# A change to a kernel

A Trainium2 kernel in raw Bass. Each change is traced through the code before it is run; then its result is given, and at the end why.

## The inputs

From the reference program:

~~~python
kernel_name = 'mk_gnn_resnorm_d4_gnn_r8_ff4a90'
~~~

The reference program's inputs, by name, type and shape:

~~~text
x: float32 [6250, 64]
src: int32 [206250]
dst: int32 [206250]
edge_attr_32: float32 [206250, 32]
edge_attr_64: float32 [206250, 64]
L0_gnn_Wq: float32 [64, 64]
L0_gnn_Wk: float32 [64, 64]
L0_gnn_Wv: float32 [64, 64]
L0_gnn_Wo: float32 [64, 64]
L1_gnn_W1n: float32 [64, 128]
L1_gnn_b1n: float32 [128]
L1_gnn_W2n: float32 [128, 64]
L1_gnn_b2n: float32 [64]
L1_gnn_W1e: float32 [32, 64]
L1_gnn_b1e: float32 [64]
L1_gnn_W2e: float32 [64, 64]
L1_gnn_b2e: float32 [64]
L1_gnn_res_w: float32 [1]
L1_gnn_dp_scale: float32 [1]
L1_gnn_gamma: float32 [64]
L1_gnn_beta: float32 [64]
L2_gnn_Wq: float32 [64, 64]
L2_gnn_Wk: float32 [64, 64]
L2_gnn_We: float32 [64, 64]
L2_gnn_Wv: float32 [64, 64]
L3_gnn_W1: float32 [64, 128]
L3_gnn_b1: float32 [128]
L3_gnn_W2: float32 [128, 64]
L3_gnn_b2: float32 [64]
~~~

## The kernel

This version passes the check below. Parts that the changes do not touch are left out, as marked.

~~~python
import concourse.bass as bass
from concourse import mybir
from contextlib import ExitStack
from types import SimpleNamespace
P = 128
GROUP = 8
CHUNK = 4
BIG = 1.0e30
SLOPE = 0.1
EPS = 1.0e-5
CHAIN2 = 4
def build_gnn(nc, x, src, dst, edge_attr_32, edge_attr_64,
              L0_gnn_Wq, L0_gnn_Wk, L0_gnn_Wv, L0_gnn_Wo,
              L1_gnn_W1n, L1_gnn_b1n, L1_gnn_W2n, L1_gnn_b2n, L1_gnn_W1e, L1_gnn_b1e,
              L1_gnn_W2e, L1_gnn_b2e, L1_gnn_res_w, L1_gnn_dp_scale, L1_gnn_gamma, L1_gnn_beta,
              L2_gnn_Wq, L2_gnn_Wk, L2_gnn_We, L2_gnn_Wv,
              L3_gnn_W1, L3_gnn_b1, L3_gnn_W2, L3_gnn_b2, out):
    f32, i32 = mybir.dt.float32, mybir.dt.int32
    ALU, ACT, AX = mybir.AluOpType, mybir.ActivationFunctionType, mybir.AxisListType.X
    N, D = x.shape
    E = src.shape[0]
    H = 4
    DH = D // H
    DE = edge_attr_32.shape[1]
    HID = L3_gnn_W1.shape[1]
    A = D + H
    TILES = -(-E // P)
    GROUPS = -(-TILES // GROUP)
    GROUPS += GROUPS % 2
    PAIRS = GROUPS // 2
    EG = GROUP * P
    LAST = GROUPS - 1
    TAIL_TILES = (E - LAST * EG) // P
    TAIL_ROWS = (E - LAST * EG) % P
    assert 0 < TAIL_TILES < GROUP and TAIL_ROWS
    CG = 7
    CHAINS = -(-GROUPS // CG)
    SG = CHAINS * CG
    LEN = CG * EG
    SP_ = H * CHAINS
    assert SP_ <= P
    NAT = -(-SG * GROUP // P)
    FULL = TILES - 1
    NODE_TILES = -(-(N + P) // P)
    NODE_TILES += -NODE_TILES % CHUNK
    CHUNKS = NODE_TILES // CHUNK
    NPAD = NODE_TILES * P
    NREM = N % P
    NFULL = N // P
    CD = CHUNK * D
    CP = CHUNK * P
    def dram(name, shape, dt=f32):
        return nc.dram_tensor(name, shape, dt, kind="Internal").ap()
# ... lines 54 to 66 left out
    with ctx:
        def sb(name, shape, dt=f32):
            return ctx.enter_context(nc.sbuf_tensor(name, shape, dt))
        def sem(name):
            return ctx.enter_context(nc.semaphore(name))
        def sems(prefix, names):
            return SimpleNamespace(**{n: sem(f"{prefix}_{n}") for n in names.split()})
        src_idx = sb("src_idx", [P, NAT * P], i32)
# ... lines 75 to 78 left out
        ident = sb("ident", [P, P])
# ... lines 80 to 84 left out
        w_2n = sb("w_2n", [HID, D])
        w_1e = sb("w_1e", [P, P // DE, 2 * D])
        w_2e = sb("w_2e", [P, D])
        w_nat = sb("w_nat", [D, 4 * D])
        w_2 = sb("w_2", [D, 3 * D])
        w_e = sb("w_e", [P, 2 * D])
        w_g1 = sb("w_g1", [D, HID])
        w_g2 = sb("w_g2", [HID, D])
        b_1n = sb("b_1n", [HID, 1])
        b_1e = sb("b_1e", [P, 1])
        b_g1 = sb("b_g1", [HID, 1])
        b_2n = sb("b_2n", [1, D])
        b_2e = sb("b_2e", [1, D])
        b_g2 = sb("b_g2", [P, D])
        gamma = sb("gamma", [P, D])
        beta = sb("beta", [P, D])
        gains = sb("gains", [P, 2])
        gain = sb("gain", [P, 1])
        index = sb("index", [P, 2, GROUP], i32)
        rows = sb("rows", [P, 2, GROUP, 2 * D])
        window = sb("window", [P, 2, GROUP, D])
        onehot = sb("onehot", [P, 2, GROUP, P])
        onehot_t = sb("onehot_t", [P, 2, GROUP, P])
        message = sb("message", [P, 2, GROUP, A])
        product = sb("product", [P, 2, GROUP, D])
        score = sb("score", [P, 2, H * GROUP])
        score_t = sb("score_t", [H * GROUP, 2, P])
        edge_in = sb("edge_in", [P, 2, GROUP, D])
        edge_t = sb("edge_t", [P, 2, 4, P])
        hidden_t = onehot_t
        big = sb("big", [P, 3 * (LEN + 2)])
        line_s = big[0:SP_, 0:LEN]
        line_d = big[0:SP_, LEN:2 * LEN + 2]
        line_r = big[0:SP_, 2 * LEN + 2:3 * LEN + 4]
        chain_cols = sb("chain_cols", [P, 8])
        chain_rows = sb("chain_rows", [1, 4, P])
        bank = [ctx.enter_context(nc.psum_tensor(f"bank{i}", [P, 2, 512], f32)) for i in range(4)]
        def banks(n, k=1):
            return bank[n // 2][:, n % 2, :] if k == 1 else bank[n // 2][:].rearrange("p a b -> p (a b)")
        block = ctx.enter_context(nc.Block())
        def gathers(name):
            return [sem(f"{name}_gathered{u}") for u in range(2)]
        filled = sem("filled")
        consts = sem("consts")
# ... lines 129 to 159 left out
        A0 = sems("scores", "index onehot onehot_ps onehot_t expanded product score score_ps score_t")
        A0.gathered, A0.window = gathers("scores"), [sem(f"scores_window{u}") for u in range(2)]
        A0.spilled, A0.stored = [sem(f"scores_v_out{u}") for u in range(2)], [sem(f"scores_out{u}") for u in range(2)]
# ... lines 163 to 165 left out
        B0.gathered, B0.edge = gathers("gated"), [sem(f"gated_edge{u}") for u in range(2)]
        C0 = sems("attend", "index onehot onehot_ps onehot_t expanded edge_ps edge_t edge_mm chain weights "
                            "message reduced added")
        C0.gathered, C0.window = gathers("attend"), [sem(f"attend_window{u}") for u in range(2)]
        C0.edge = [sem(f"attend_edge{u}") for u in range(2)]
        G0 = sems("gin_a", "index onehot reduced added")
        G0.gathered = gathers("gin_a")
        G1 = sems("gin_b", "index onehot reduced added")
        G1.gathered = gathers("gin_b")
        NATW = NAT * P
# ... lines 176 to 184 left out
        W = NODE_TILES * D
# ... lines 186 to 193 left out
        chunk_m = big[:, at + 3 * CP + 3 * CD:at + 3 * CP + 4 * CD].rearrange("p (t f) -> p t f", f=D)
# ... lines 195 to 197 left out
        stage_a = big[:, at + CD:at + CD + CP]
        assert at + CD + CP <= 3 * (LEN + 2)
        chunk_x = banks(0)[0:D, :]
        chunk_a = banks(1)[:, 0:CHUNK * A].rearrange("p (t f) -> p t f", f=A)
        chunk_u = banks(4)[:, :]
        chunk_v = banks(5)[:, 0:CD].rearrange("p (t f) -> p t f", f=D)
        def chunk_w(t):
            return bank[1][:, t // 2, (t % 2) * 3 * D:(t % 2 + 1) * 3 * D]
        def tiles(i):
            return bass.ds(i * CHUNK, CHUNK)
        def loop_pairs(eng, body):
            body(0, True, False)
            with eng.Fori(1, PAIRS - 1) as i:
                body(i, False, False)
            body(PAIRS - 1, False, True)
        def loop_chunks(eng, body):
            body(0, True)
            with eng.Fori(1, CHUNKS) as i:
                body(i, False)
        def heads(ap):
            return ap.rearrange("p t (h d) -> p t h d", h=H)
        def blocks_of(v):
            c = FULL // P
            yield (slice(0, P), slice(0, c), slice(0, P)), v[0:c * P * P].rearrange("(c p e) -> p c e", p=P, e=P)
            yield (slice(0, FULL - c * P), c, slice(0, P)), v[c * P * P:FULL * P].rearrange("(p e) -> p e", e=P)
            yield (slice(FULL - c * P, FULL - c * P + 1), c, slice(0, E - FULL * P)), v[FULL * P:E].rearrange("(p e) -> p e", p=1)
        def row_of(v):
            return v.rearrange("(a n) -> a n", a=1)
# ... lines 226 to 242 left out
        WEIGHTS_IN = 16 * len(weight_loads)
        GRAPH_IN = 16 * 6
        assert NFULL % CHUNK == 0
        NODES_IN = 16 * (NFULL // CHUNK + 1)
        LINES_OUT = 16 * (3 + SG - GROUPS)
        def store_tables(sp, K, parts):
            with sp.Fori(0, CHUNKS) as i:
                sp.wait_ge(K.proj, parts * (i + 1))
                if parts == 2:
                    sp.dma_start(kv_table.rearrange("(t p) f -> p t f", p=P)[:, tiles(i), :],
                                 chunk_p[:, :, 0:2 * D]).then_inc(K.table, 16)
                    sp.dma_start(q_table.rearrange("(t p) f -> p t f", p=P)[:, tiles(i), :],
                                 chunk_p[:, :, 2 * D:3 * D]).then_inc(K.table, 16)
                else:
                    sp.dma_start(xt_table.rearrange("(t p) f -> p t f", p=P)[:, tiles(i), :],
                                 chunk_p[:, :, 0:D]).then_inc(K.table, 16)
        def load_edges(sp, C, edges, g, u, first, tail):
            to = edge_in[:, u, :, :].rearrange("p k f -> p (k f)")[:, 0:GROUP * edges.shape[1]].rearrange(
                "p (k f) -> p k f", k=GROUP)
            if not first:
                sp.wait_ge(C.edge_ps, g - 1)
            if not tail:
                sp.dma_start(to, edges[bass.ds(g * EG, EG), :].rearrange("(k p) f -> p k f", p=P)).then_inc(C.edge[u], 16)
            else:
                at = LAST * EG
                sp.dma_start(to[:, 0:TAIL_TILES, :], edges[at:at + TAIL_TILES * P, :].rearrange(
                    "(k p) f -> p k f", p=P)).then_inc(C.edge[u], 16)
                sp.dma_start(to[0:TAIL_ROWS, TAIL_TILES, :], edges[at + TAIL_TILES * P:E, :]).then_inc(C.edge[u], 16)
        def edge_landed(i, tail):
            return 16 * (PAIRS - 1) + 32 if tail else 16 * (i + 1)
        def load_windows(sp, C, regs, edges):
            if C is A0:
                sp.wait_ge(K0.table, 32 * CHUNKS)
            else:
                sp.wait_ge(K2.table, 32 * CHUNKS)
            def body(i, first, last):
                for u in range(2):
                    g = 2 * i + u
                    if edges is not None:
                        load_edges(sp, C, edges, g, u, first, last and u == 1)
                    if not first:
                        sp.wait_ge(C.expanded, g - 1)
                        sp.nop()
                    sp.load(regs, starts[0:1, bass.ds(g * GROUP, GROUP)])
                    for k in range(GROUP):
                        at = sp.snap(regs[k], min_val=0, max_val=N - 1)
                        sp.dma_start(window[:, u, k, :], q_table[bass.ds(at, P), :]).then_inc(C.window[u], 16)
            loop_pairs(sp, body)
        def line_views(h):
            on = slice(h * CHAINS, (h + 1) * CHAINS)
            return (line_s[on, :].rearrange("c (g n) -> c g n", g=CG),
                    s_edges.rearrange("(c g) (h k) e -> h c g (k e)", g=CG, h=H)[h],
                    line_d[on, :],
                    line_r[on, 0:LEN].rearrange("c (g n) -> c g n", g=CG),
                    p_edges.rearrange("(c g) (h k) e -> h c g (k e)", g=CG, h=H)[h])
# ... lines 298 to 311 left out
        def values_dma(sp):
            for u in range(2):
                sp.wait_ge(A0.spilled[u], 16 * PAIRS)
            sp.wait_ge(probs_out, 16 * H)
            def body(i, first, last):
                for u in range(2):
                    g = 2 * i + u
                    if not first:
                        sp.wait_ge(A1.message, g - 1)
                    sp.dma_start(edge_in[:, u, :, :].rearrange("p k f -> p (k f)"),
                                 v_edges[bass.ds(g, 1)].rearrange("a p n -> (a p) n")).then_inc(A1.edge[u], 16)
                    sp.dma_start(score_t[:, u, :], p_edges[bass.ds(g, 1)].rearrange("a r e -> (a r) e")).then_inc(A1.probs[u], 16)
            loop_pairs(sp, body)
        def gated_dma(sp):
            loop_pairs(sp, lambda i, first, last: [
                load_edges(sp, B0, edge_attr_32, 2 * i + u, u, first, last and u == 1) for u in range(2)])
        def gathered_rows(u, width):
            return rows[:, u, :, :].rearrange("p k f -> p (k f)")[:, 0:GROUP * width].rearrange("p (k f) -> p k f", k=GROUP)
        def gather(pool, C, table, width, users):
            def body(i, first, last):
                for u in range(2):
                    g = 2 * i + u
                    if not first:
                        for s, n in users:
                            if isinstance(s, list):
                                pool.wait_ge(s[u], n * i)
                            else:
                                pool.wait_ge(s, n * (g - 1))
                    nc.gpsimd.tensor_copy(index[:, u, :], src_idx[:, bass.ds(g * GROUP, GROUP)]).then_inc(C.index, 1)
                    pool.wait_ge(C.index, g + 1)
                    pool.wait_ge(consts, 4)
                    for k in range(GROUP):
                        pool.indirect_dma_start(gathered_rows(u, width)[:, k, :], None, table,
                                                bass.IndirectOffsetOnAxis(index[:, u, k:k + 1], 0)
                                                ).then_inc(C.gathered[u], 16)
            loop_pairs(pool, body)
        def landed(i):
            return 16 * GROUP * (i + 1)
        def stage_nodes(act, K, i, first):
            if not first:
                act.wait_ge(K.xt_ps, i)
            nc.scalar.copy(stage_x, nodes[:, tiles(i), :]).then_inc(K.staged, 1)
        def stage_sums(act, O, i, first, width):
            if not first:
                act.wait_ge(O.acc_ps, i)
            nc.scalar.copy(stage_a[0:width, :], acc[0:width, bass.ds(i * CP, CP)]).then_inc(O.staged, 1)
        def stage_act(act, O, C, width):
            act.wait_ge(C.added, GROUP * GROUPS)
            loop_chunks(act, lambda i, first: stage_sums(act, O, i, first, width))
        def square_root(act, n):
            act.wait_ge(variance, n)
            nc.scalar.activation(stats[:, 1, :], stats[:, 1, :], ACT.Sqrt).then_inc(root, 1)
        def copy_projections(act, K, parts):
            def body(i, first):
                stage_nodes(act, K, i, first)
                act.wait_ge(K.xt_ps, i + 1)
                nc.scalar.copy(chunk_t, chunk_x).then_inc(K.xt, 1)
                act.wait_ge(K.proj_ps, i + 1)
                if not first:
                    act.wait_ge(K.table, 16 * parts * i)
                nc.scalar.copy(chunk_p[:, 0:2, :], bank[1][:, 0, 0:6 * D].rearrange("p (t f) -> p t f", t=2)).then_inc(K.proj, 1)
                nc.scalar.copy(chunk_p[:, 2:4, :], bank[1][:, 1, 0:6 * D].rearrange("p (t f) -> p t f", t=2)).then_inc(K.proj, 1)
            loop_chunks(act, body)
        def scores_act(act):
            def body(i, first, last):
                for u in range(2):
                    g = 2 * i + u
                    act.wait_ge(A0.onehot_ps, g + 1)
                    if not first:
                        act.wait_ge(A0.expanded, g - 1)
                    nc.scalar.copy(onehot_t[:, u, :, :], bank[u][:].rearrange("p a (k j) -> p (a k) j", j=P)
                                   ).then_inc(A0.onehot_t, 1)
                    act.wait_ge(A0.gathered[u], landed(i))
                    act.dma_start(v_edges[bass.ds(g, 1)].rearrange("a p (k f) -> (a p) k f", k=GROUP),
                                  rows[:, u, :, D:2 * D]).then_inc(A0.spilled[u], 16)
                    act.wait_ge(A0.score_ps, g + 1)
                    if not first:
                        act.wait_ge(A0.stored[u], 16 * i)
                    nc.scalar.mul(score_t[:, u, :], bank[3][0:H * GROUP, u, 0:P], DH ** -0.5).then_inc(A0.score_t, 1)
                    act.wait_ge(A0.score_t, g + 1)
                    act.dma_start(s_edges[bass.ds(g, 1)].rearrange("a r e -> (a r) e"), score_t[:, u, :]
                                  ).then_inc(A0.stored[u], 16)
            loop_pairs(act, body)
        def mixed_act(act):
            act.wait_ge(A1.added, GROUP * GROUPS)
            def body(i, first):
                stage_sums(act, O0, i, first, A)
                act.wait_ge(O0.mixed_ps, i + 1)
                if not first:
                    act.wait_ge(O0.proj_ps, i)
                nc.scalar.copy(chunk_t, chunk_x).then_inc(O0.mixed_t, 1)
            loop_chunks(act, body)
        def mlp_act(act):
            act.wait_ge(normed, 1)
            def body(i, first):
                stage_nodes(act, K1, i, first)
                act.wait_ge(K1.xt_ps, i + 1)
                nc.scalar.copy(chunk_t, chunk_x).then_inc(K1.xt, 1)
                act.wait_ge(K1.hid_ps, i + 1)
                if not first:
                    act.wait_ge(K1.leaky, i)
                nc.scalar.activation(chunk_h, chunk_u, ACT.Identity, bias=b_1n[:, 0:1]).then_inc(K1.hid, 1)
                act.wait_ge(K1.proj_ps, i + 1)
                if not first:
                    act.wait_ge(K1.table, 16 * i)
                nc.scalar.copy(chunk_p[:, :, 0:D], chunk_v).then_inc(K1.proj, 1)
            loop_chunks(act, body)
        def gated_act(act):
            def body(i, first, last):
                for u in range(2):
                    g = 2 * i + u
                    act.wait_ge(B0.edge_ps, g + 1)
                    if not first:
                        act.wait_ge(B0.hid_ps, g - 1)
                    nc.scalar.copy(edge_t[:, u, 0:2, :], bank[2][:, 0, 0:2 * P].rearrange("p (m e) -> p m e", m=2)
                                   ).then_inc(B0.edge_t, 1)
                    act.wait_ge(B0.hid_ps, g + 1)
                    if not first:
                        act.wait_ge(B0.edge_mm, g - 1)
                    hid = bank[1][:].rearrange("p a (k e) -> p (a k) e", e=P)
                    nc.scalar.activation(hidden_t[0:D, u, :, :], hid[0:D], ACT.Identity, bias=b_1e[0:D, 0:1]
                                         ).then_inc(B0.hid, 1)
                    nc.scalar.activation(hidden_t[D:P, u, :, :], hid[D:P], ACT.Relu, bias=b_1e[D:P, 0:1]
                                         ).then_inc(B0.hid, 1)
            loop_pairs(act, body)
        def attend_act(act):
            def body(i, first, last):
                for u in range(2):
                    g = 2 * i + u
                    act.wait_ge(C0.onehot_ps, g + 1)
                    if not first:
                        act.wait_ge(C0.expanded, g - 1)
                        act.wait_ge(C0.edge_mm, g - 1)
                    nc.scalar.copy(onehot_t[:, u, :, :], bank[1][:].rearrange("p a (k j) -> p (a k) j", j=P)
                                   ).then_inc(C0.onehot_t, 1)
                    act.wait_ge(C0.edge_ps, g + 1)
                    nc.scalar.copy(edge_t[:, u, :, :], bank[3][:, 0, :].rearrange("p (m e) -> p m e", m=4)
                                   ).then_inc(C0.edge_t, 1)
                    act.wait_ge(C0.chain, CHAIN2 * (g + 1))
                    if not first:
                        act.wait_ge(C0.reduced, g - 1)
                    nc.scalar.activation(message[:, u, :, D:A], score[:, u, :].rearrange("p (k h) -> p k h", h=H),
                                         ACT.Exp, scale=DH ** -0.5).then_inc(C0.weights, 1)
            loop_pairs(act, body)
        def gin_act(act):
            act.wait_ge(G0.added, GROUP * GROUPS)
            def body(i, first):
                stage_nodes(act, M3, i, first)
                act.wait_ge(M3.hid_ps, i + 1)
                nc.scalar.activation(chunk_h, chunk_u, ACT.Relu, bias=b_g1[:, 0:1]).then_inc(M3.hid, 1)
                act.wait_ge(M3.proj_ps, i + 1)
                nc.scalar.copy(mix[:, tiles(i), :], chunk_v).then_inc(M3.proj, 1)
            loop_chunks(act, body)
        def turn_nodes(pe, i, K):
            pe.wait_ge(K.staged, i + 1)
            pe.wait_ge(consts, 4)
            for t in range(CHUNK):
                last = nc.tensor.transpose(chunk_x[:, t * P:(t + 1) * P],
                                           stage_x[:, t, :], ident[:])
            last.then_inc(K.xt_ps, 1)
        def project(pe, K, w):
            def body(i, first):
                if not first:
                    pe.wait_ge(K.xt, i)
                turn_nodes(pe, i, K)
                pe.wait_ge(K.xt, i + 1)
                if not first:
                    pe.wait_ge(K.proj, 2 * i)
                for t in range(CHUNK):
                    last = nc.tensor.matmul(chunk_w(t), chunk_t[:, t * P:(t + 1) * P], w[:], start=True, stop=True)
                last.then_inc(K.proj_ps, 1)
            loop_chunks(pe, body)
        def expand(C, u, to):
            for k in range(GROUP):
                last = nc.tensor.matmul(to[:, k * D:(k + 1) * D], onehot_t[:, u, k, :], window[:, u, k, :],
                                        start=True, stop=True)
            last.then_inc(C.expanded, 1)
        def turn_onehots(C, u, to):
            for k in range(GROUP):
                last = nc.tensor.transpose(to[:, k // 4, k % 4 * P:(k % 4 + 1) * P], onehot[:, u, k, :], ident[:])
            last.then_inc(C.onehot_ps, 1)
        def reduce(C, u, to, width, of):
            for k in range(GROUP):
                last = nc.tensor.matmul(to[0:width, k // 4, k % 4 * P:(k % 4 + 1) * P], of(k), onehot[:, u, k, :],
                                        start=True, stop=True)
            last.then_inc(C.reduced, 1)
        def scores_pe(pe):
            pe.wait_ge(K0.proj, 2 * CHUNKS)
            def body(i, first, last):
                for u in range(2):
                    g = 2 * i + u
                    pe.wait_ge(A0.onehot, g + 1)
                    if not first:
                        pe.wait_ge(A0.onehot_t, g - 1)
                    pe.wait_ge(consts, 4)
                    turn_onehots(A0, u, bank[u])
                    pe.wait_ge(A0.onehot_t, g + 1)
                    pe.wait_ge(A0.window[u], landed(i))
                    if not first:
                        pe.wait_ge(A0.product, g - 1)
                    expand(A0, u, bank[2][:, u, :])
                    pe.wait_ge(A0.score, g + 1)
                    if not first:
                        pe.wait_ge(A0.score_t, g - 1)
                    pe.wait_ge(consts, 4)
                    nc.tensor.transpose(bank[3][0:H * GROUP, u, 0:P], score[:, u, :], ident[:]).then_inc(A0.score_ps, 1)
            loop_pairs(pe, body)
        def chains_pe(pe):
            for n in range(2):
                pe.wait_ge(chains_dve, 2 * n + 1)
                for m in range(2):
                    last = nc.tensor.transpose(banks(0)[0:1, m * P:m * P + SP_], chain_cols[0:SP_, 4 * n + m:4 * n + m + 1],
                                               ident[0:SP_, 0:SP_])
                last.then_inc(chains_ps, 1)
                pe.wait_ge(chains_dve, 2 * n + 2)
                nc.tensor.transpose(banks(1)[0:SP_, 0:1], chain_rows[0:1, 2, n:n + SP_],
                                    ident[0:1, 0:1]).then_inc(chains_ps, 1)
        def values_pe(pe):
            def body(i, first, last):
                for u in range(2):
                    g = 2 * i + u
                    pe.wait_ge(A1.probs[u], 16 * (i + 1))
                    if not first:
                        pe.wait_ge(A1.message, g - 1)
                    pe.wait_ge(consts, 4)
                    nc.tensor.transpose(bank[3][:, u, 0:H * GROUP], score_t[:, u, :], ident[0:H * GROUP, 0:H * GROUP]
                                        ).then_inc(A1.weights_ps, 1)
                    pe.wait_ge(A1.message, g + 1)
                    if not first:
                        pe.wait_ge(A1.added, GROUP * (g - 1))
                    reduce(A1, u, bank[u], A, lambda k: message[:, u, k, :])
            loop_pairs(pe, body)
        def turn_sums(pe, O, C, width):
            def body(i, first):
                if not first:
                    pe.wait_ge(O.mixed if O is O2 else O.added, i)
                turn_chunk_sums(pe, i, O, width)
            loop_chunks(pe, body)
        def turn_chunk_sums(pe, i, O, width):
            pe.wait_ge(O.staged, i + 1)
            pe.wait_ge(consts, 4)
            for t in range(CHUNK):
                last = nc.tensor.transpose(chunk_a[:, t, 0:width], stage_a[0:width, t * P:(t + 1) * P],
                                           ident[0:width, 0:width])
            last.then_inc(O.acc_ps, 1)
        def mix_out_pe(pe):
            def body(i, first):
                if not first:
                    pe.wait_ge(O0.mixed, i)
                turn_chunk_sums(pe, i, O0, A)
                pe.wait_ge(O0.mixed, i + 1)
                if not first:
                    pe.wait_ge(O0.mixed_t, i)
                pe.wait_ge(consts, 4)
                for t in range(CHUNK):
                    last = nc.tensor.transpose(chunk_x[:, t * P:(t + 1) * P], chunk_m[:, t, :], ident[:])
                last.then_inc(O0.mixed_ps, 1)
                pe.wait_ge(O0.mixed_t, i + 1)
                if not first:
                    pe.wait_ge(O0.added, i)
                for t in range(CHUNK):
                    last = nc.tensor.matmul(chunk_v[:, t, :], chunk_t[:, t * P:(t + 1) * P], w_o[:], start=True, stop=True)
                last.then_inc(O0.proj_ps, 1)
            loop_chunks(pe, body)
        def mlp_pe(pe):
            pe.wait_ge(normed, 1)
            def body(i, first):
                if not first:
                    pe.wait_ge(K1.xt, i)
                turn_nodes(pe, i, K1)
                pe.wait_ge(K1.xt, i + 1)
                if not first:
                    pe.wait_ge(K1.hid, i)
                nc.tensor.matmul(chunk_u, w_1n[:], chunk_t, start=True, stop=True).then_inc(K1.hid_ps, 1)
                pe.wait_ge(K1.leaky, i + 1)
                if not first:
                    pe.wait_ge(K1.proj, i)
                for t in range(CHUNK):
                    nc.tensor.matmul(chunk_v[:, t, :], chunk_l[:, t * P:(t + 1) * P], w_2n[:], start=True, stop=False)
                    last = nc.tensor.matmul(chunk_v[:, t, :], ones[:], b_2n[:], start=False, stop=True)
                last.then_inc(K1.proj_ps, 1)
            loop_chunks(pe, body)
        def gated_pe(pe):
            pe.wait_ge(w_scaled, 2)
            pe.wait_ge(K1.proj, CHUNKS)
            def body(i, first, last_pair):
                for u in range(2):
                    g = 2 * i + u
                    pe.wait_ge(B0.edge[u], edge_landed(i, last_pair and u == 1))
                    if not (first and u == 0):
                        pe.wait_ge(B0.edge_t, g)
                    flat = edge_in[:, u, :, :].rearrange("p k f -> p (k f)")
                    for m in range(2):
                        last = nc.tensor.transpose(bank[2][:, 0, m * P:(m + 1) * P], flat[:, m * P:(m + 1) * P], ident[:])
                    last.then_inc(B0.edge_ps, 1)
                    if not (first and u == 0):
                        reduce_last(pe, B0, g, 1 - u, bank[3 * (1 - u)], D, lambda k: message[:, 1 - u, k, 0:D], first)
                    pe.wait_ge(B0.edge_t, g + 1)
                    if not (first and u == 0):
                        pe.wait_ge(B0.hid, 2 * g)
                    for k in range(GROUP):
                        last = nc.tensor.matmul(bank[1][:, k // 4, k % 4 * P:(k % 4 + 1) * P], w_1e[:, k % (P // DE), :],
                                                edge_t[:, u, k * DE // P, :], start=True, stop=True)
                    last.then_inc(B0.hid_ps, 1)
                    pe.wait_ge(B0.hid, 2 * (g + 1))
                    if not (first and u == 0):
                        pe.wait_ge(B0.message, g)
                    for k in range(GROUP):
                        to = bank[2][:, 1, k * D:(k + 1) * D]
                        nc.tensor.matmul(to, hidden_t[:, u, k, :], w_2e[:], start=True, stop=False)
                        last = nc.tensor.matmul(to, ones[:], b_2e[:], start=False, stop=True)
                    last.then_inc(B0.edge_mm, 1)
            loop_pairs(pe, body)
            pe.wait_ge(B0.message, GROUPS)
            pe.wait_ge(B0.added, GROUP * (GROUPS - 2))
            reduce(B0, 1, bank[3], D, lambda k: message[:, 1, k, 0:D])
        def reduce_last(pe, C, g, v, to, width, of, no_wait):
            pe.wait_ge(C.message, g)
            if not no_wait:
                pe.wait_ge(C.added, GROUP * (g - 2) + 1)
            reduce(C, v, to, width, of)
        def attend_pe(pe):
            pe.wait_ge(K2.proj, 2 * CHUNKS)
            def body(i, first, last_pair):
                for u in range(2):
                    g = 2 * i + u
                    start = first and u == 0
                    pe.wait_ge(C0.onehot, g + 1)
                    if not start:
                        pe.wait_ge(C0.onehot_t, g)
                    turn_onehots(C0, u, bank[1])
                    pe.wait_ge(C0.edge[u], edge_landed(i, last_pair and u == 1))
                    if not start:
                        pe.wait_ge(C0.edge_t, g)
                    for m in range(4):
                        last = nc.tensor.transpose(bank[3][:, 0, m * P:(m + 1) * P],
                                                   edge_in[:, u, 2 * m:2 * m + 2, :].rearrange("p k f -> p (k f)"), ident[:])
                    last.then_inc(C0.edge_ps, 1)
                    if not start:
                        pe.wait_ge(C0.message, g)
                        if not (first and u == 1):
                            pe.wait_ge(C0.added, GROUP * (g - 1))
                        reduce(C0, 1 - u, bank[0], A, lambda k: message[:, 1 - u, k, :])
                    pe.wait_ge(C0.onehot_t, g + 1)
                    pe.wait_ge(C0.window[u], landed(i))
                    if not start:
                        pe.wait_ge(C0.chain, CHAIN2 * g)
                    expand(C0, u, bank[2][:, 0, :])
                    pe.wait_ge(C0.edge_t, g + 1)
                    for m in range(GROUP // 2):
                        last = nc.tensor.matmul(bank[2][:, 1, m * 2 * D:(m + 1) * 2 * D], edge_t[:, u, m, :], w_e[:],
                                                start=True, stop=True)
                    last.then_inc(C0.edge_mm, 1)
            loop_pairs(pe, body)
            pe.wait_ge(C0.message, GROUPS)
            pe.wait_ge(C0.added, GROUP * (GROUPS - 1))
            reduce(C0, 1, bank[0], A, lambda k: message[:, 1, k, :])
        def gin_pe(pe, G):
            def body(i, first, last):
                for u in range(2):
                    g = 2 * i + u
                    pe.wait_ge(G.onehot, g + 1)
                    pe.wait_ge(G.gathered[u], landed(i))
                    if not first:
                        pe.wait_ge(G.added, GROUP * (g - 1))
                    reduce(G, u, bank[u], D, lambda k: gathered_rows(u, D)[:, k, :])
            loop_pairs(pe, body)
        def gin_mid_pe(pe):
            def body(i, first):
                if not first:
                    pe.wait_ge(M3.sum, i)
                turn_nodes(pe, i, M3)
                pe.wait_ge(M3.sum, i + 1)
                if not first:
                    pe.wait_ge(M3.hid, i)
                nc.tensor.matmul(chunk_u, w_g1[:], chunk_t, start=True, stop=True).then_inc(M3.hid_ps, 1)
                pe.wait_ge(M3.hid, i + 1)
                if not first:
                    pe.wait_ge(M3.proj, i)
                for t in range(CHUNK):
                    last = nc.tensor.matmul(chunk_v[:, t, :], chunk_h[:, t * P:(t + 1) * P], w_g2[:], start=True, stop=True)
                last.then_inc(M3.proj_ps, 1)
            loop_chunks(pe, body)
        def clear_sums():
            nc.vector.memset(acc[:], 0.0).then_inc(zeroed, 1)
        roots = [0]
        def layer_norm(dve, v, link, signal):
# ... lines 699 to 711 left out
            else:
                link(last)
        def quotients(dve, O, i, first, to, eps):
            if not first:
                dve.wait_ge(O.mixed_ps if O is O0 else O.mixed, i)
            nc.vector.tensor_scalar_add(chunk_d, chunk_a[:, :, D:A], eps).then_inc(O.den, 1)
            dve.wait_ge(O.den, 2 * i + 1)
            nc.vector.reciprocal(chunk_d, chunk_d).then_inc(O.den, 1)
            dve.wait_ge(O.den, 2 * i + 2)
            nc.vector.tensor_tensor(heads(to), heads(chunk_a[:, :, 0:D]), chunk_d.unsqueeze(3).to_broadcast([P, CHUNK, H, DH]),
                                    ALU.mult).then_inc(O.mixed, 1)
        def one_hots(dve, C, g, u):
            nc.vector.tensor_tensor(onehot[:, u, :, :], iota[:].unsqueeze(1).to_broadcast([P, GROUP, P]),
                                    dst_rel[:, bass.ds(g * GROUP, GROUP)].unsqueeze(2).to_broadcast([P, GROUP, P]),
                                    ALU.is_equal).then_inc(C.onehot, 1)
        def add_sums(dve, C, g, ps, width, regs, first):
            dve.wait_ge(C.reduced, g + 1)
            dve.load(regs, starts[0:1, bass.ds(g * GROUP, GROUP)])
            for k in range(GROUP):
                at = dve.snap(regs[k], min_val=0, max_val=N - 1)
                if not (first and k == 0):
                    dve.wait_ge(C.added, g * GROUP + k)
                to = acc[0:width, bass.ds(at, P)]
                nc.vector.tensor_tensor(to, to, ps[0:width, k // 4, k % 4 * P:(k % 4 + 1) * P], ALU.add).then_inc(C.added, 1)
        def weighted(dve, u, values):
            return nc.vector.tensor_tensor(heads(message[:, u, :, 0:D]), heads(values),
                                           message[:, u, :, D:A].unsqueeze(3).to_broadcast([P, GROUP, H, DH]), ALU.mult)
        def scores_dve(dve):
            def body(i, first, last):
                for u in range(2):
                    g = 2 * i + u
                    if not first:
                        dve.wait_ge(A0.onehot_ps, g - 1)
                    one_hots(dve, A0, g, u)
                    dve.wait_ge(A0.expanded, g + 1)
                    dve.wait_ge(A0.gathered[u], landed(i))
                    if not first:
                        dve.wait_ge(A0.score, g - 1)
                    nc.vector.tensor_tensor(product[:, u, :, :], rows[:, u, :, 0:D],
                                            bank[2][:, u, :].rearrange("p (k f) -> p k f", k=GROUP), ALU.mult
                                            ).then_inc(A0.product, 1)
                    dve.wait_ge(A0.product, g + 1)
                    if not first:
                        dve.wait_ge(A0.score_ps, g - 1)
                    nc.vector.tensor_reduce(score[:, u, :].rearrange("p (h k) -> p k h", h=H),
                                            heads(product[:, u, :, :]), AX, ALU.add).then_inc(A0.score, 1)
            loop_pairs(dve, body)
        def maxima_dve(dve, link):
# ... lines 760 to 790 left out
            def body(i, first, last):
                for u in range(2):
                    g = 2 * i + u
                    if not first:
                        dve.wait_ge(A1.reduced, g - 1)
                    one_hots(dve, A1, g, u)
                    dve.wait_ge(A1.weights_ps, g + 1)
                    nc.vector.tensor_copy(message[:, u, :, D:A], bank[3][:, u, 0:H * GROUP].rearrange("p (h k) -> p k h", h=H)
                                          ).then_inc(A1.weights, 1)
                    dve.wait_ge(A1.weights, g + 1)
                    dve.wait_ge(A1.edge[u], 16 * (i + 1))
                    weighted(dve, u, edge_in[:, u, :, :]).then_inc(A1.message, 1)
                    if not (first and u == 0):
                        add_sums(dve, A1, g - 1, bank[1 - u], A, regs, first and u == 1)
            loop_pairs(dve, body)
            add_sums(dve, A1, GROUPS - 1, bank[1], A, regs, False)
        def gated_dve(dve, regs):
            dve.wait_ge(zeroed, 2)
            def body(i, first, last):
                for u in range(2):
                    g = 2 * i + u
                    if not first:
                        dve.wait_ge(B0.reduced, g - 1)
                    one_hots(dve, B0, g, u)
                    if not (first and u == 0):
                        add_sums(dve, B0, g - 1, bank[3 * (1 - u)], D, regs, first and u == 1)
                    dve.wait_ge(B0.edge_mm, g + 1)
                    dve.wait_ge(B0.gathered[u], landed(i))
                    nc.vector.tensor_tensor(message[:, u, :, 0:D], gathered_rows(u, D),
                                            bank[2][:, 1, :].rearrange("p (k f) -> p k f", k=GROUP), ALU.mult
                                            ).then_inc(B0.message, 1)
            loop_pairs(dve, body)
            add_sums(dve, B0, GROUPS - 1, bank[3], D, regs, False)
        def attend_dve(dve, regs):
            dve.wait_ge(zeroed, 3)
            def body(i, first, last):
                for u in range(2):
                    g = 2 * i + u
                    if not first:
                        dve.wait_ge(C0.reduced, g - 1)
                    one_hots(dve, C0, g, u)
                    if not (first and u == 0):
                        add_sums(dve, C0, g - 1, bank[0], A, regs, first and u == 1)
                    dve.wait_ge(C0.expanded, g + 1)
                    dve.wait_ge(C0.gathered[u], landed(i))
                    qd = bank[2][:, 0, :].rearrange("p (k f) -> p k f", k=GROUP)
                    ee = bank[2][:, 1, :].rearrange("p (k f) -> p k f", k=GROUP)
                    nc.vector.tensor_tensor(product[:, u, :, :], rows[:, u, :, 0:D], qd, ALU.mult).then_inc(C0.chain, 1)
                    dve.wait_ge(C0.chain, CHAIN2 * g + 1)
                    dve.wait_ge(C0.edge_mm, g + 1)
                    nc.vector.tensor_tensor(product[:, u, :, :], product[:, u, :, :], ee, ALU.mult).then_inc(C0.chain, 1)
                    dve.wait_ge(C0.chain, CHAIN2 * g + 2)
                    if not first:
                        dve.wait_ge(C0.weights, g - 1)
                    nc.vector.tensor_reduce(score[:, u, :].rearrange("p (k h) -> p k h", h=H),
                                            heads(product[:, u, :, :]), AX, ALU.add).then_inc(C0.chain, 1)
                    dve.wait_ge(C0.chain, CHAIN2 * g + 3)
                    nc.vector.tensor_scalar(score[:, u, :], score[:, u, :], 5.0 * DH ** 0.5, -5.0 * DH ** 0.5,
                                            ALU.min, ALU.max).then_inc(C0.chain, 1)
                    dve.wait_ge(C0.weights, g + 1)
                    weighted(dve, u, rows[:, u, :, D:2 * D]).then_inc(C0.message, 1)
            loop_pairs(dve, body)
            add_sums(dve, C0, GROUPS - 1, bank[0], A, regs, False)
        def gin_dve(dve, G, regs):
            dve.wait_ge(zeroed, 4 if G is G0 else 5)
            def body(i, first, last):
                for u in range(2):
                    g = 2 * i + u
                    if not first:
                        dve.wait_ge(G.reduced, g - 1)
                    one_hots(dve, G, g, u)
                    if not (first and u == 0):
                        add_sums(dve, G, g - 1, bank[1 - u], D, regs, first and u == 1)
            loop_pairs(dve, body)
            add_sums(dve, G, GROUPS - 1, bank[1], D, regs, False)
        @block.sync
        def _(sp):
# ... lines 868 to 875 left out
            for to, v in weight_loads:
                sp.dma_start(to, v).then_inc(weights_in, 16)
            sp.wait_ge(graph_cast, 2)
            sp.dma_start(dst_line[0:1, 0:P], minus).then_inc(lines_out, 16)
            sp.dma_start(dst_line[0:1, P:P + NAT * P * P].rearrange("a (c p e) -> (a p) c e", p=P, e=P), flt_dst).then_inc(lines_out, 16)
            sp.dma_start(start_line.rearrange("c p -> p c"), start_i, allow_slow_non_contiguous=True).then_inc(lines_out, 16)
            for g in range(GROUPS, SG):
                sp.dma_start(s_edges[g], blank).then_inc(lines_out, 16)
# ... lines 884 to 903 left out
        @block.gpsimd
        def _(pool):
            nc.gpsimd.memset(ones[:], 1.0).then_inc(consts, 1)
            nc.gpsimd.memset(ident[:], 0.0).then_inc(consts, 1)
            nc.gpsimd.iota(iota[:], pattern=[[1, P]], base=0, channel_multiplier=0,
                           allow_small_or_imprecise_dtypes=True).then_inc(consts, 1)
            pool.wait_ge(consts, 3)
            nc.gpsimd.affine_select(out=ident[:], in_=ident[:], compare_op=ALU.not_equal, fill=1.0, base=0,
                                    pattern=[[-1, P]], channel_multiplier=1).then_inc(consts, 1)
            pool.wait_ge(graph_out, 2)
            pool.wait_ge(K0.table, 32 * CHUNKS)
            gather(pool, A0, kv_table, 2 * D, [(A0.product, 1), (A0.spilled, 16)])
            pool.wait_ge(K1.table, 16 * CHUNKS)
            gather(pool, B0, xt_table, D, [(B0.message, 1)])
            pool.wait_ge(K2.table, 32 * CHUNKS)
# ... lines 919 to 994 left out
            def link(ins):
                steps[0] += 1
                ins.then_inc(norm, 1)
                dve.wait_ge(norm, steps[0])
# ... lines 999 to 1023 left out
            def mixed(i, first):
                dve.wait_ge(O0.acc_ps, i + 1)
                quotients(dve, O0, i, first, chunk_m, 1e-9)
                dve.wait_ge(O0.proj_ps, i + 1)
                nc.vector.tensor_tensor(nodes[:, tiles(i), :], nodes[:, tiles(i), :], chunk_v, ALU.add).then_inc(O0.added, 1)
# ... lines 1029 to 1032 left out
            def leaky(i, first):
                dve.wait_ge(K1.hid, i + 1)
                if not first:
                    dve.wait_ge(K1.proj_ps, i)
                nc.vector.scalar_tensor_tensor(chunk_l, chunk_h, SLOPE, chunk_h, ALU.mult, ALU.max).then_inc(K1.leaky, 1)
            loop_chunks(dve, leaky)
            gated_dve(dve, regs)
            def gated_out(i, first):
                dve.wait_ge(O1.acc_ps, i + 1)
                nc.vector.scalar_tensor_tensor(mix[:, tiles(i), :], chunk_a[:, :, 0:D], gain[:, 0:1],
                                               nodes[:, tiles(i), :], ALU.mult, ALU.add).then_inc(O1.added, 1)
# ... lines 1044 to 1052 left out
            def attend_out(i, first):
                dve.wait_ge(O2.acc_ps, i + 1)
                quotients(dve, O2, i, first, mix[:, tiles(i), :], 1e-6)
# ... lines 1056 to 1061 left out
            def gin_sum(i, first):
                dve.wait_ge(M3.xt_ps, i + 1)
                if not first:
                    dve.wait_ge(M3.hid_ps, i)
                nc.vector.tensor_tensor(chunk_t, chunk_x, acc[0:D, bass.ds(i * CP, CP)], ALU.add).then_inc(M3.sum, 1)
# ... lines 1067 to 1070 left out
            def gin_out(i, first):
                dve.wait_ge(O3.acc_ps, i + 1)
                nc.vector.tensor_tensor(mix[:, tiles(i), :], mix[:, tiles(i), :], chunk_a[:, :, 0:D], ALU.add).then_inc(O3.added, 1)
# ... lines 1074 to 1078 left out
_INS = ["x", "src", "dst", "edge_attr_32", "edge_attr_64",
# ... lines 1080 to 1084 left out
def kernel(**inputs):
# ... lines 1086 to 1091 left out
    for name in _INS:
        a = _np.ascontiguousarray(inputs[name])
        arrays[f"in_{name}_dram"] = a
        args.append(nc.dram_tensor(f"in_{name}_dram", a.shape, _mybir.dt.from_np(a.dtype), kind="ExternalInput").ap())
    shape = tuple(inputs["x"].shape)
    args.append(nc.dram_tensor("out_0_dram", shape, _mybir.dt.float32, kind="ExternalOutput").ap())
# ... lines 1098 to 1101 left out
~~~

## The check

Each version is built for the chip and then run in the instruction-level simulator with its race detector on. The run must end, and the outputs must be finite and agree with the reference within bounds. A version can fail by a data race, a semaphore race, a deadlock, NaN or inf, wrong values, a read of memory that it has not written, or a refusal by the build. The simulator fills memory that was never written with NaN and refuses most reads of bytes that still belong to an earlier tile. The race detector takes semaphore waits and drains, with what follows from them, as order. Queue order serves between TensorE's matmuls and transposes, except in the row-tile case below; on another engine it does not order a compute instruction's write after an earlier compute instruction's read, whatever the distance. It also counts as data races, when nothing orders them, two engines on one PSUM bank and 32-partition quadrant, reads included; two matmuls from different row tiles of one tiling mode into one bank and quadrant; and two Pool instructions in which different Q7 cores both read or both write the same 16 partitions, the cores being counted from each operand's start partition. A wait on an engine's compute instruction covers its earlier compute instructions. Most reads of SBUF or PSUM bytes last written under another tensor's name are refused, padding included.

## Change 1, to the kernel above

~~~diff
--- before.py
+++ after.py
@@ -5,6 +5,7 @@
 P = 128
 GROUP = 8
 CHUNK = 4
+INDEXES = 4
 BIG = 1.0e30
 SLOPE = 0.1
 EPS = 1.0e-5
@@ -28,6 +29,7 @@
     GROUPS = -(-TILES // GROUP)
     GROUPS += GROUPS % 2
     PAIRS = GROUPS // 2
+    assert (GROUPS - 2) % INDEXES == 0
     EG = GROUP * P
     LAST = GROUPS - 1
     TAIL_TILES = (E - LAST * EG) // P
@@ -100,7 +102,7 @@
         beta = sb("beta", [P, D])
         gains = sb("gains", [P, 2])
         gain = sb("gain", [P, 1])
-        index = sb("index", [P, 2, GROUP], i32)
+        index = sb("index", [P, INDEXES, GROUP], i32)
         rows = sb("rows", [P, 2, GROUP, 2 * D])
         window = sb("window", [P, 2, GROUP, D])
         onehot = sb("onehot", [P, 2, GROUP, P])
@@ -328,23 +330,31 @@
         def gathered_rows(u, width):
             return rows[:, u, :, :].rearrange("p k f -> p (k f)")[:, 0:GROUP * width].rearrange("p (k f) -> p k f", k=GROUP)
         def gather(pool, C, table, width, users):
-            def body(i, first, last):
-                for u in range(2):
-                    g = 2 * i + u
-                    if not first:
-                        for s, n in users:
-                            if isinstance(s, list):
-                                pool.wait_ge(s[u], n * i)
-                            else:
-                                pool.wait_ge(s, n * (g - 1))
-                    nc.gpsimd.tensor_copy(index[:, u, :], src_idx[:, bass.ds(g * GROUP, GROUP)]).then_inc(C.index, 1)
-                    pool.wait_ge(C.index, g + 1)
-                    pool.wait_ge(consts, 4)
-                    for k in range(GROUP):
-                        pool.indirect_dma_start(gathered_rows(u, width)[:, k, :], None, table,
-                                                bass.IndirectOffsetOnAxis(index[:, u, k:k + 1], 0)
-                                                ).then_inc(C.gathered[u], 16)
-            loop_pairs(pool, body)
+            def body(g, pair, m, first, last):
+                u = m % 2
+                if not first:
+                    for s, n in users:
+                        if isinstance(s, list):
+                            pool.wait_ge(s[u], n * pair)
+                        else:
+                            pool.wait_ge(s, n * (g - 1))
+                pool.wait_ge(C.index, g + 1)
+                if not last:
+                    nc.gpsimd.tensor_copy(index[:, (m + 1) % INDEXES, :], src_idx[:, bass.ds((g + 1) * GROUP, GROUP)]
+                                          ).then_inc(C.index, 1)
+                for k in range(GROUP):
+                    pool.indirect_dma_start(gathered_rows(u, width)[:, k, :], None, table,
+                                            bass.IndirectOffsetOnAxis(index[:, m, k:k + 1], 0)
+                                            ).then_inc(C.gathered[u], 16)
+            nc.gpsimd.tensor_copy(index[:, 0, :], src_idx[:, 0:GROUP]).then_inc(C.index, 1)
+            body(0, 0, 0, True, False)
+            body(1, 0, 1, True, False)
+            with pool.Fori(0, (GROUPS - 2) // INDEXES - 1) as i:
+                for v in range(INDEXES):
+                    body(INDEXES * i + 2 + v, INDEXES // 2 * i + 1 + v // 2, (2 + v) % INDEXES, False, False)
+            for v in range(INDEXES):
+                g = GROUPS - INDEXES + v
+                body(g, g // 2, g % INDEXES, False, v == INDEXES - 1)
         def landed(i):
             return 16 * GROUP * (i + 1)
         def stage_nodes(act, K, i, first):
@@ -462,11 +472,12 @@
                 act.wait_ge(M3.proj_ps, i + 1)
                 nc.scalar.copy(mix[:, tiles(i), :], chunk_v).then_inc(M3.proj, 1)
             loop_chunks(act, body)
+        def turned(to, of, eye):
+            return nc.tensor.matmul(to, of, eye, start=True, stop=True)
         def turn_nodes(pe, i, K):
             pe.wait_ge(K.staged, i + 1)
-            pe.wait_ge(consts, 4)
             for t in range(CHUNK):
-                last = nc.tensor.transpose(chunk_x[:, t * P:(t + 1) * P],
+                last = turned(chunk_x[:, t * P:(t + 1) * P],
                                            stage_x[:, t, :], ident[:])
             last.then_inc(K.xt_ps, 1)
         def project(pe, K, w):
@@ -503,7 +514,6 @@
                     pe.wait_ge(A0.onehot, g + 1)
                     if not first:
                         pe.wait_ge(A0.onehot_t, g - 1)
-                    pe.wait_ge(consts, 4)
                     turn_onehots(A0, u, bank[u])
                     pe.wait_ge(A0.onehot_t, g + 1)
                     pe.wait_ge(A0.window[u], landed(i))
@@ -513,8 +523,7 @@
                     pe.wait_ge(A0.score, g + 1)
                     if not first:
                         pe.wait_ge(A0.score_t, g - 1)
-                    pe.wait_ge(consts, 4)
-                    nc.tensor.transpose(bank[3][0:H * GROUP, u, 0:P], score[:, u, :], ident[:]).then_inc(A0.score_ps, 1)
+                    turned(bank[3][0:H * GROUP, u, 0:P], score[:, u, :], ident[:]).then_inc(A0.score_ps, 1)
             loop_pairs(pe, body)
         def chains_pe(pe):
             for n in range(2):
@@ -533,8 +542,7 @@
                     pe.wait_ge(A1.probs[u], 16 * (i + 1))
                     if not first:
                         pe.wait_ge(A1.message, g - 1)
-                    pe.wait_ge(consts, 4)
-                    nc.tensor.transpose(bank[3][:, u, 0:H * GROUP], score_t[:, u, :], ident[0:H * GROUP, 0:H * GROUP]
+                    turned(bank[3][:, u, 0:H * GROUP], score_t[:, u, :], ident[0:H * GROUP, 0:H * GROUP]
                                         ).then_inc(A1.weights_ps, 1)
                     pe.wait_ge(A1.message, g + 1)
                     if not first:
@@ -549,9 +557,8 @@
             loop_chunks(pe, body)
         def turn_chunk_sums(pe, i, O, width):
             pe.wait_ge(O.staged, i + 1)
-            pe.wait_ge(consts, 4)
             for t in range(CHUNK):
-                last = nc.tensor.transpose(chunk_a[:, t, 0:width], stage_a[0:width, t * P:(t + 1) * P],
+                last = turned(chunk_a[:, t, 0:width], stage_a[0:width, t * P:(t + 1) * P],
                                            ident[0:width, 0:width])
             last.then_inc(O.acc_ps, 1)
         def mix_out_pe(pe):
@@ -562,9 +569,8 @@
                 pe.wait_ge(O0.mixed, i + 1)
                 if not first:
                     pe.wait_ge(O0.mixed_t, i)
-                pe.wait_ge(consts, 4)
                 for t in range(CHUNK):
-                    last = nc.tensor.transpose(chunk_x[:, t * P:(t + 1) * P], chunk_m[:, t, :], ident[:])
+                    last = turned(chunk_x[:, t * P:(t + 1) * P], chunk_m[:, t, :], ident[:])
                 last.then_inc(O0.mixed_ps, 1)
                 pe.wait_ge(O0.mixed_t, i + 1)
                 if not first:
~~~

### Trace

1. Diff, in order.
 - `INDEXES = 4` and `assert (GROUPS - 2) % INDEXES == 0`.
 - `index` goes from `[P, 2, GROUP]` to `[P, 4, GROUP]` i32.
 - `gather` is rewritten: a peeled copy plus groups 0 and 1, a loop of four groups per trip, then four tail groups. The copy for g+1 is issued before the DMAs of g. Its `consts` wait goes.
 - `turned` is new: a plain fp32 matmul against the identity. It serves `turn_nodes` (bank 0), the score turn (bank[3]), `values_pe` (bank[3]), `turn_chunk_sums` (banks(1)) and the `chunk_m` turn (bank 0).
 - `wait_ge(consts, 4)` is removed in `turn_nodes`, twice in `scores_pe`, and in `values_pe`, `turn_chunk_sums` and `mix_out_pe`.

2. Assertion and space. `index` grows from 64 to 128 bytes per partition, which is small. Whether GROUPS is 2 mod 4 depends on E, which is the 206250 of `src`. The existing code only makes GROUPS even. With that E, TILES is 1612 and GROUPS is 202, so the assertion holds.

3. Coverage of groups. Take GROUPS = 14. The peel handles g = 0 and 1. The loop runs `Fori(0, 2)`: i=0 gives g = 2,3,4,5 and i=1 gives 6,7,8,9. The tail starts at 14-4 = 10 and gives 10 to 13. Every group occurs once.
 - Slots: the loop's m is 2,3,0,1. For g=2 that is 2%4, and for g=9 it is 1 = 9%4. The tail's `g % INDEXES` gives 2,3,0,1.
 - `u = m % 2` equals g%2.
 - Pair: `2*i + 1 + v//2` gives 1,1,2,2 at i=0 and 3,3,4,4 at i=1, which is g//2. The tail gives 5,5,6,6.
 - For `A0.spilled[u]`, g=2 waits 16*1, as the old `n * i` did. The indices agree.

4. `C.index`. The initial copy makes it 1. Body 0 waits 1, then copies group 1 to slot 1 (value 2). Body 1 waits 2 and copies group 2 to slot 2. Body g waits g+1, and the increment to g+2 comes only after that wait, so one copy is pending at a time. The last body, g=13, waits 14 and copies nothing. There are 14 copies for 14 waits: no hang and no ambiguous count. The last copy reads `src_idx` columns (GROUPS-1)*8 to GROUPS*8, the same range as before.

5. Does the earlier copy overwrite a slot still read by a DMA? At body g it writes slot (g+1)%4, last read by group g-3.
 - At g=3 it writes slot 0, used by group 0. The wait is `A0.product >= 2`, so the products of groups 0 and 1 are done. Each waited `A0.gathered[u] >= landed(i)`, 128 for the first pair, the full count of its eight DMAs. The Trainium skill's page on DMA says the full increment means that the data has landed, so the index reads are over.
 - In the middle, g=6 writes slot 3, read by g=3. `product >= 5` covers groups 0 to 4.
 - In the tail, g=12 writes slot 1, read by g=9. `product >= 11` covers it.
 - B0 does the same through `B0.message`, whose DVE lines wait `B0.gathered`. `attend_dve` and `gin_pe` also wait on gathered rows, but the users lists of the later calls are not printed.
 Only g-3 has to be finished, while the wait covers g-2, so there is a group to spare.

6. Start of the next gather. Slots 0, 1 and 2 are written with no user wait. Slots 0 and 1 belonged to GROUPS-2 and GROUPS-1, exactly the groups that the two old slots held, and slot 2 to the older GROUPS-4. For B0, `K1.table >= 16*CHUNKS` comes first, and it depends on `normed` after all of layer 0. The waits before G0 and G1 lie in left-out lines, which the diff does not touch. Their demand has not become stricter.

7. Does `rows` lose protection? The DMAs of g still come after the user waits of g, so the row slot of g-2 is free. The Pool's `consts` wait protected nothing that a gather reads, since `ident`, `ones` and `iota` are not operands there.

8. `turned` as arithmetic and legality. A matmul gives lhsT.T @ rhs.
 - `stage_x[:, t, :]` [128,64] with I128 gives [64,128], into 128 columns of `chunk_x`.
 - `score` [128,32] gives [32,128].
 - `score_t` [32,128] with I32 gives [128,32].
 - `stage_a` [68,128] with I68 gives [128,68].
 - `chunk_m` [128,64] gives [64,128].
 Operands are fp32 in SBUF and outputs fp32 in PSUM, within one bank each. Orientation and size are right.

9. Does `start=True` break an open group? It clears the has_written bits of its bank and quadrants, as the Trainium skill states, but not data. The four turns in bank 0 are each complete with `stop=True`. `bank[3]` holds no partial sum in `scores_pe` or `values_pe`. In `mlp_pe` the two-part sum is in bank 5, not bank 0. Nothing open is cut.

10. Can a matmul spread what a transpose kept local? A NaN or inf times 0 would poison a whole output row.
 - Padding nodes: windows read `q_table` up to row N-1+127 and pass it through the `expand` matmul, so those rows must already be finite for K0 and K2.
 - `acc` is memset whole, and the divisors get 1e-9 or 1e-6, so `chunk_m` is finite for empty nodes.
 - Attention weights already enter `reduce` through `message`, where a NaN would spread in any case.
 - Scores are products of finite rows.
 The 1e30 marks in `chains_pe` still use `transpose`. Nothing non-finite is found.

11. Removed PE waits: who orders `ident` before its readers? Pool writes it by memset and `affine_select`, which brings `consts` to 4. From the score turn on, `A0.score` follows `A0.product`, which follows DMAs issued after a wait on `A0.index`, a Pool instruction later than the `affine_select`; that covers `ident` and also `ones` for `mlp_pe`. The open readers are K0's `turn_nodes` and the first `turn_onehots`. `K0.staged` is an ACT copy of `nodes`, and no printed line ties it to Pool.

12. Is there an earlier PE wait? The tensor block is in left-out lines and is unchanged. Indices are loaded with tiles along partitions by `blocks_of`, yet `gather` and `one_hots` read them with edges along partitions, and `graph_out` is awaited before gathering. That layout change points to TensorE turns with `ident` ahead of `project`, behind their own wait. One such wait would make every removed one redundant. The printed lines show no missing order, but they do not prove its presence.

13. Weighing. The gather rotation closes by number, and the identity matmuls are exact in shape and banks. The riskiest new access is the early copy into slot (g+1)%4, closed by `pool.wait_ge(s, n * (g - 1))` over consumers that waited on the gathered rows. The residual risk is an unseen first wait on `consts` in the tensor block (a race on `ident`). The forecast is a pass.

Verdict before the run: it passes the check (chance of passing: 82 in 100).

### Result

The version passed the check.

## Why change 1 passed

A near version failed with a data race:

~~~text
RaceCondition: Single-core race (core 0)
WRITE(index) without proper synchronization with prior op READ(index) that updates scores_gathered0 to 16, but this WRITE only waited on scores_gathered0 >= 0.
Prior Instruction I-1090 :  PL DMACopy out=[dt.float32@rows_set:[[2048, 128], [1, 128]]] in=[dt.float32@kv_table_set:[[128, 6656], [1, 128]], dt.int32@index_set:[[16, 128], [1, 1]], R[Pool_last_index_1088]] queue=qPoolDynamic mode=Copy oob_is_err=True cce_op=AluOpType.bypass single_packet=False ant_dge_precooked=False  update:S[scores_gathered0]+=16
[cut]
~~~

From that version to this one:

~~~diff
--- before.py
+++ after.py
@@ -6,4 +6,5 @@
 GROUP = 8
 CHUNK = 4
+INDEXES = 4
 BIG = 1.0e30
 SLOPE = 0.1
@@ -29,4 +30,5 @@
     GROUPS += GROUPS % 2
     PAIRS = GROUPS // 2
+    assert (GROUPS - 2) % INDEXES == 0
     EG = GROUP * P
     LAST = GROUPS - 1
@@ -101,5 +103,5 @@
         gains = sb("gains", [P, 2])
         gain = sb("gain", [P, 1])
-        index = sb("index", [P, 2, GROUP], i32)
+        index = sb("index", [P, INDEXES, GROUP], i32)
         rows = sb("rows", [P, 2, GROUP, 2 * D])
         window = sb("window", [P, 2, GROUP, D])
@@ -329,23 +331,29 @@
             return rows[:, u, :, :].rearrange("p k f -> p (k f)")[:, 0:GROUP * width].rearrange("p (k f) -> p k f", k=GROUP)
         def gather(pool, C, table, width, users):
+            def body(g, pair, m, first, last):
+                u = m % 2
+                if not first:
+                    for s, n in users:
+                        if isinstance(s, list):
+                            pool.wait_ge(s[u], n * pair)
+                        else:
+                            pool.wait_ge(s, n * (g - 1))
+                pool.wait_ge(C.index, g + 1)
+                if not last:
+                    nc.gpsimd.tensor_copy(index[:, (m + 1) % INDEXES, :], src_idx[:, bass.ds((g + 1) * GROUP, GROUP)]
+                                          ).then_inc(C.index, 1)
+                for k in range(GROUP):
+                    pool.indirect_dma_start(gathered_rows(u, width)[:, k, :], None, table,
+                                            bass.IndirectOffsetOnAxis(index[:, m, k:k + 1], 0)
+                                            ).then_inc(C.gathered[u], 16)
             nc.gpsimd.tensor_copy(index[:, 0, :], src_idx[:, 0:GROUP]).then_inc(C.index, 1)
-            def body(i, first, last):
-                for u in range(2):
-                    g = 2 * i + u
-                    if not first:
-                        for s, n in users:
-                            if isinstance(s, list):
-                                pool.wait_ge(s[u], n * i)
-                            else:
-                                pool.wait_ge(s, n * (g - 1))
-                    pool.wait_ge(C.index, g + 1)
-                    if not (last and u == 1):
-                        nc.gpsimd.tensor_copy(index[:, 1 - u, :], src_idx[:, bass.ds((g + 1) * GROUP, GROUP)]
-                                              ).then_inc(C.index, 1)
-                    for k in range(GROUP):
-                        pool.indirect_dma_start(gathered_rows(u, width)[:, k, :], None, table,
-                                                bass.IndirectOffsetOnAxis(index[:, u, k:k + 1], 0)
-                                                ).then_inc(C.gathered[u], 16)
-            loop_pairs(pool, body)
+            body(0, 0, 0, True, False)
+            body(1, 0, 1, True, False)
+            with pool.Fori(0, (GROUPS - 2) // INDEXES - 1) as i:
+                for v in range(INDEXES):
+                    body(INDEXES * i + 2 + v, INDEXES // 2 * i + 1 + v // 2, (2 + v) % INDEXES, False, False)
+            for v in range(INDEXES):
+                g = GROUPS - INDEXES + v
+                body(g, g // 2, g % INDEXES, False, v == INDEXES - 1)
         def landed(i):
             return 16 * GROUP * (i + 1)
~~~

The easiest place to break is the copy moved ahead of the gathers. Body g writes `index[:, (m + 1) % INDEXES, :]`, the slot for g+1, while recent indirect DMAs may still be reading `index`. Its guard is `pool.wait_ge(s, n * (g - 1))`. For `A0.product` this covers groups 0 to g-2, and each product waited `A0.gathered[u]` at its full count.

With `INDEXES = 4` that slot was last read by group g-3, one group inside the cover. Bodies 0 and 1 have no user wait, but they write slots 1 and 2, which this gather has not yet read.

The near version kept two slots and wrote `index[:, 1 - u, :]`, last read by g-1. The wait never reaches g-1. At g = 1 there is no user wait at all, so the copy into slot 0 meets group 0's gathers. The message fits: the prior read is the DMA that "updates scores_gathered0 to 16", the first on that semaphore, and the write "only waited on scores_gathered0 >= 0".

The deciding rule is the DMA page's, and the message applies it: a DMA's reads are known to be finished once its full semaphore count has been waited for, and the near version's copy had waited for none of it. Issue on the same Pool queue does not supply that.

The trace in hindsight. The forecast was right. Step 5 decided it: the recount gives slot 0 at g=3 (last reader 0, cover 0 to 1), slot 3 at g=6 (reader 3, cover 0 to 4) and slot 1 at g=12 (reader 9, cover 0 to 10). 

The build bears out that the assertion on GROUPS holds. Step 12 rested on left-out lines and a guess about earlier turns with `ident`; the pass shows that the simulator found no race there, though the line that orders it stays unseen. Step 6 relied in part on unseen waits before the later gathers, and the simulator reported nothing there either. Behaviour on a chip: not run.

To carry over. When an index copy is moved ahead of the indirect DMAs of the current group, compare the last group that read the slot being written with the last group that the preceding waits prove complete. Do this also for the first bodies, which skip the waits.
